# A change to a kernel

A Trainium2 kernel in raw Bass. Each change is traced through the code before it is run; then its result is given, and at the end why.

## The inputs

From the reference program:

~~~python
kernel_name = 'mk_decoder_preln_d1_seqx_r4_41ae4d'
~~~

The reference program's inputs, by name, type and shape:

~~~text
x: float32 [8, 512, 256]
ctx_1024: float32 [8, 64, 256]
mask_SxS2_ik1: int32 [512, 64]
L0_attn_w_q: float32 [16, 64, 256]
L0_attn_w_k: float32 [16, 64, 256]
L0_attn_w_v: float32 [16, 64, 256]
L0_attn_w_o: float32 [1024, 256]
L0_xattn_Wq: float32 [256, 256]
L0_xattn_bq: float32 [256]
L0_xattn_Wk: float32 [256, 256]
L0_xattn_bk: float32 [256]
L0_xattn_Wv: float32 [256, 256]
L0_xattn_bv: float32 [256]
L0_ffn_w1_w: float32 [1024, 256]
L0_ffn_w1_s: float32 [1024]
L0_ffn_w2_w: float32 [1024, 256]
L0_ffn_w2_s: float32 [1024]
L0_ffn_h1_w: float32 [1024, 1024]
L0_ffn_h1_s: float32 [1024]
L0_ffn_h2_w: float32 [1024, 1024]
L0_ffn_h2_s: float32 [1024]
L0_ffn_w3_w: float32 [256, 1024]
L0_ffn_w3_s: float32 [256]
~~~

## The kernel

This version passes the check below. Parts that the changes do not touch are left out, as marked.

~~~python
import concourse.bass as bass
from concourse import mybir
from contextlib import ExitStack
B, T, C, H = 8, 512, 256, 16
NT = 4
NEG = -1e30
EPS = 1e-5
NG, NP = B * H, B * H // 2
class Waits:
    def __init__(self, e):
        self.e, self.at = e, {}
    def wait_ge(self, sem, n):
# ... lines 13 to 36 stand in the diff
    o += [("consts",), ("ln", 0, 0), ("xload", 1), ("xk", 0), ("xk", 1), ("xt", 0, 0), ("xq", 0)]
    o += [("xv", w) for w in range(4)]
    j = 5
    for n, kind in ((0, "xs"), (2, "xe"), (2, "xpt"), (1, "xo"), (0, "ln"), (1, "xt"), (6, None)):
        for _ in range(n):
            o.append(("piece", j))
            j += 1
            if j == 9:
                o.append(("flag", 2))
        if kind in ("ln", "xt"):
            o.append((kind, 0, 1))
# ... lines 48 to 50 left out
    beside = {("w", 7): (("xt", 0),), ("h", 0): (("xq",),), ("h", 1): (("xs",), ("xe",)), ("h", 3): (("xpt",),),
# ... lines 52 to 95 left out
def program(nc, A, out):
    RMAX = bass.bass_isa.ReduceOp.max
    f32, f32r, i32 = mybir.dt.float32, mybir.dt.float32r, mybir.dt.int32
    ACT, ALU, AX = mybir.ActivationFunctionType, mybir.AluOpType, mybir.AxisListType
    root = ExitStack()
    x1_d = nc.dram_tensor("x1_scratch", (B, T, C), f32, kind="Internal").ap()
    x2_d = nc.dram_tensor("x2_scratch", (B, T, C), f32, kind="Internal").ap()
    h_d = nc.dram_tensor("h_scratch", (B, 8, 128, T), f32, kind="Internal").ap()
    x_in = A["x"].rearrange("b (t p) c -> b p t c", p=128)
    x1_v = x1_d.rearrange("b (t p) c -> b p t c", p=128)
    x2_v = x2_d.rearrange("b (t p) c -> b p t c", p=128)
    out_v = out.rearrange("b (t p) c -> b p t c", p=128)
    def sem(name):
        return root.enter_context(nc.semaphore(name))
    def sbf(cx, name, shape, dt=f32):
# ... lines 111 to 138 stand in the diff
    s1c = sbf(root, "s1c", [128, 4, 8])
    s3b = sbf(root, "s3b", [128, 256])
    hw = sbf(root, "hw", [128, 2, 8, 1024], f32r)
    rmax = [sbf(root, f"rmax{i}", [128, 16]) for i in range(2)]
    flag = [sbf(root, f"flag{i}", [128, 2]) for i in range(3)]
    XWq = sbf(root, "XWq", [128, 2, 2, 256], f32r)
    kT = sbf(root, "kT", [128, 2, 2, 512], f32r)
    vT = sbf(root, "vT", [128, 4, 2, 256], f32r)
    bqk = sbf(root, "bqk", [128, 2, 2])
    m01 = sbf(root, "m01", [128, 256])
    mneg = sbf(root, "mneg", [128, 256])
    xs = [sbf(root, f"xs{i}", [128, NT, 256]) for i in range(2)]
# ... lines 151 to 154 left out
    sf = sbf(root, "sf0", [128, 4, 64])
    pf = [sbf(root, f"pf{i}", [128, 4, 128]) for i in range(2)]
    pT = sbf(root, "pT0", [128, 2, 512], f32r)
    sm = sbf(root, "sm0", [128, NT, 9])
    st = sbf(root, "st0", [128, 12])
    gt = [sbf(root, f"gt{i}", [128, 512]) for i in range(2)]
    go = sbf(root, "go", [128, 1024])
    stg = sbf(root, "stg", [128, 1024])
    cx = ExitStack()
    XWk = sbf(cx, "XWk", [128, 2, 2, 256], f32r)
    XWv = sbf(cx, "XWv", [128, 2, 2, 256], f32r)
    ctr = sbf(cx, "ctr", [128, 2, 2, 512], f32r)
# ... lines 167 to 181 stand in the diff
    s_T, s_pthi, s_ptlo = sem("s_T"), sem("s_pthi"), sem("s_ptlo")
    s_av, s_ytmp, s_y = sem("s_av"), sem("s_ytmp"), sem("s_y")
    s_yhi, s_ylo = sem("s_yhi"), sem("s_ylo")
    s_o, s_xacc = sem("s_o"), sem("s_xacc")
    flat = lambda w, i: w[:, i, :, :].rearrange("p k f -> p (k f)")
    own = (slice(0, 64), slice(64, 128))
    OFF = {0: 0, 1: 512, 3: 896, 2: 1024}
# ... lines 189 to 203 stand in the diff
        kind = item[0]
        if kind == "xt":
            return s_xlo, 2 * item[1] + item[2] + 1
        if kind in "kq":
# ... lines 208 to 217 stand in the diff
            e.matmul(dst, whi, xlo, start=False, stop=False)
            return e.matmul(dst, wlo, xhi, start=False, stop=last)
        def beside(item):
            kind, bank = item[0], psum[Gbank[item]]
            if item in before:
                w.wait_ge(*side_done(before[item]))
            if kind == "xt":
                _, b, j = item
                w.wait_ge(s_const, 2)
                w.wait_ge(s_ln, 4 * b + 4)
                for t in range(NT):
                    m = e.transpose(bank[:, t * 128:t * 128 + 128], xn[:, t, j * 128:j * 128 + 128], ident[:, :])
                m.then_inc(s_xnT, 1)
            elif kind in "kq":
                P = item[1]
                b, fs = P // 8, slice(P % 8 * 128, P % 8 * 128 + 128)
                W, X = (Wk if kind == "k" else Wq), XTb[b % 2]
                w.wait_ge(s_alo, K_W if kind == "k" else Q_W)
                w.wait_ge(s_xlo, xT_done(b))
                for c in range(2):
                    m = mm3(bank[:, :], W[:, 0, c, fs], W[:, 1, c, fs], X[:, 0, c, :], X[:, 1, c, :], c == 0, c == 1)
                m.then_inc(s_qk, 1)
            elif kind == "v":
                _, Hf, t = item
                b, hh = divmod(Hf, 2)
                X, ts, fs = XTb[b % 2], slice(t * 128, t * 128 + 128), slice(hh * 512, hh * 512 + 512)
                w.wait_ge(s_alo, V_W)
                w.wait_ge(s_xlo, xT_done(b))
                for c in range(2):
# ... lines 247 to 252 stand in the diff
                w.wait_ge(s_ylo, 2 * Qr + 2)
                for t in (2 * tt, 2 * tt + 1):
                    o, ts = bank[:, t % 2 * 256:t % 2 * 256 + 256], slice(t * 128, t * 128 + 128)
                    for i in range(2):
                        P = 2 * Qr + i
# ... lines 258 to 332 stand in the diff
                _, b, j = item
# ... lines 334 to 347 stand in the diff
                w.wait_ge(s_av, 8 * (Hf - 1))
# ... lines 349 to 378 stand in the diff
        beside(("xt", 0, 1))
        beside(("k", 0))
        piece(2)
        piece(3)
        beside(("q", 0))
        piece(4)
        piece(5)
# ... lines 386 to 413 stand in the diff
        def piece(j):
# ... lines 415 to 428 stand in the diff
            w.wait_ge(s_ln, 4 * b + 1)
            for t in range(NT):
                m = e.bn_aggr(small[:, t, 6:8], small[:, t, 0:6])
            m.then_inc(s_ln, 1)
            w.wait_ge(s_ln, 4 * b + 2)
            e.tensor_scalar(small[:, :, 8:9], small[:, :, 7:8], EPS, None, ALU.add).then_inc(s_ln, 1)
        def ln_norm(b, t0):
# ... lines 436 to 442 stand in the diff
        def beside(item):
            kind, bank = item[0], psum[Gbank[item]]
            if kind == "xt":
                _, b, j = item
                w.wait_ge(s_xhi, 2 * b + j + 1)
# ... lines 448 to 495 stand in the diff
        ln_norm(0, 0)
        ln_norm(0, 2)
        piece(0)
        piece(1)
        beside(("xt", 0, 0))
        beside(("xt", 0, 1))
        beside(("k", 0))
        piece(2)
        piece(3)
        beside(("q", 0))
        piece(4)
        piece(5)
# ... lines 508 to 563 stand in the diff
            if P >= 4:
                w.wait_ge(s_o, 2 * ((P - 4) // 2) + 2)
# ... lines 566 to 577 stand in the diff
                        pattern=[[-1, 128]], channel_multiplier=1).then_inc(s_const, 1)
# ... lines 579 to 615 stand in the diff
    O2 = later_order()
    nth = {}
    for item in O2:
        nth[item] = len([i for i in nth if i[0] == item[0]])
    s_ld2 = [sem(f"s_ld2_{k}") for k in range(6)]
    s_hi2, s_lo2v, s_lo2p = sem("s_hi2"), sem("s_lo2v"), sem("s_lo2p")
    s_cld = [sem(f"s_cld{k}") for k in range(5)]
    s_m01, s_pz = sem("s_m01"), sem("s_pz")
    s_xs = [sem("s_xs0"), sem("s_xs1")]
    s_ln2, s_rstd2 = sem("s_ln2"), sem("s_rstd2")
# ... lines 626 to 679 left out
    for item in O2:
        if item[0] == "w":
            F += [("g", *item[1:]), ("u", *item[1:])]
        elif item[0] in ("h", "gh", "gout"):
            F.append(item)
        elif item[0] in ("xk", "xv", "xs", "xpt"):
            Xi.append(item)
        elif item[0] in ("xt", "xq", "xo"):
# ... lines 688 to 723 left out
    def pe_rest(e, w):
# ... lines 725 to 744 left out
        for item in O2:
# ... lines 746 to 839 left out
            elif kind == "gout":
                b, tt = a
# ... lines 842 to 856 left out
    def act_rest(e, w):
        def copy(dst, src):
            return e.activation(dst, src, ACT.Copy)
        for item in O2:
            kind, *a = item
            if kind == "piece":
                src, hi, lo, tile, k, _ = pieces[a[0]]
                w.wait_ge(s_ld2[k], ld_at[a[0]])
                copy(hi, tile).then_inc(s_hi2, 1)
            elif kind == "xk":
                w.wait_ge(s_xkf, a[0] + 1)
                copy(kT[:, 0, a[0], :], qf[a[0]][:, :]).then_inc(s_xkhi, 1)
            elif kind == "xv":
                w.wait_ge(s_xvf, a[0] + 1)
                copy(vT[:, a[0], 0, :], qf[a[0] % 2][:, 0:256]).then_inc(s_xvhi, 1)
            elif kind == "xt":
                b, which = a
                for j in range(2):
# ... lines 875 to 879 left out
                    copy(XTs[:, 0, j, :], bank2[(*item, j)][:, :]).then_inc(s_x2hi, 1)
            elif kind == "xq":
                b = a[0]
                for m in range(2):
                    w.wait_ge(s_xqf, 2 * b + m + 1)
                    w.wait_ge(s_xS, b)
                    copy(qT[:, 0, m, :], qf[m][:, :]).then_inc(s_xqhi, 1)
            elif kind == "xe":
# ... lines 888 to 892 left out
                for t in range(4):
                    i = e.activation(pf[b % 2][:, t, o:o + 64], sf[:, t, :], ACT.Exp, bias=st[:, t:t + 1], scale=1.0,
                                     accum_out=st[:, 4 + t:5 + t])
                i.then_inc(s_xe, 1)
            elif kind == "xpt":
# ... lines 898 to 900 left out
                copy(pT[:, 0, :], bank2[item][:, :]).then_inc(s_xphi, 1)
            elif kind == "w":
# ... lines 903 to 910 left out
                e.activation(gt[n % 2][:, :], bank2["g", b, m][:, :], ACT.Silu,
                             scale=s1c[:, 0, m:m + 1]).then_inc(s_silu, 1)
                if m not in POOL_HI:
# ... lines 914 to 920 left out
                    copy(Hb[:, 0, m, :], gt[n % 2][:, :]).then_inc(s_hhi[1], 1)
            elif kind == "h":
# ... lines 923 to 929 left out
                e.activation(go_[n % 2], bank2[item][:, :], ACT.Gelu, scale=s1c[:, 2, m:m + 1]).then_inc(s_gelu, 1)
            elif kind == "w3":
                w.wait_ge(s_wl3[a[0]], 16)
                w.wait_ge(s_xS, B)
                w.wait_ge(s_xo, 2 * B)
                copy(w3f[0][:, a[0] * 1024:a[0] * 1024 + 1024], stage3[a[0]]).then_inc(s_w3hi, 1)
            elif kind == "wsplit":
                m = a[0]
                w.wait_ge(s_wl3[m % 2], 16 * (m // 2 + 2))
                w.wait_ge(s_hid, 8 * (B - 1) + m + 1)
                copy(hw[:, 0, m, :], stage3[m % 2]).then_inc(s_w3hi, 1)
            elif kind == "gh":
# ... lines 942 to 945 left out
                if n < 2:
                    w.wait_ge(s_hlo, 8 * B)
                e.activation(gt[n % 2][:, :], bank2[item][:, :], ACT.Gelu,
                             scale=s1c[:, 3, m:m + 1]).then_inc(s_gelu2, 1)
# ... lines 950 to 952 left out
                else:
                    w.wait_ge(s_hid, 8 * B)
                copy(Hb[:, 0, m, :], gt[n % 2][:, :]).then_inc(s_ghi, 1)
    def dve_rest(e, w):
        def minus(dst, x, y):
            return e.tensor_tensor(dst, x, y.bitcast(f32), ALU.subtract)
# ... lines 959 to 964 left out
        for item in O2:
            kind, *a = item
            if kind == "piece":
                src, hi, lo, tile, k, on = pieces[a[0]]
                if on == "v":
                    w.wait_ge(s_hi2, a[0] + 1)
                    minus(lo, tile, hi).then_inc(s_lo2v, 1)
# ... lines 972 to 974 left out
            elif kind == "consts":
# ... lines 976 to 978 left out
                e.tensor_scalar(mneg[:, :], m01[:, :], 1.0, 1e9, ALU.subtract, ALU.mult).then_inc(s_m01, 1)
            elif kind == "ln":
                b, which = a
                at, x = ln_at(b, which), xs[0 if which or not b else 1]
# ... lines 983 to 991 left out
                w.wait_ge(s_ln2, at + 1)
# ... lines 993 to 995 left out
                w.wait_ge(s_ln2, at + 2)
                e.tensor_scalar(sm[:, :, 8:9], sm[:, :, 7:8], EPS, None, ALU.add).then_inc(s_ln2, 1)
# ... lines 998 to 1002 left out
            elif kind == "xk":
# ... lines 1004 to 1009 left out
                e.tensor_scalar(qf[m][:, :], bank2[item][:, :], bqk[:, 1, m:m + 1], None, ALU.add).then_inc(s_xkf, 1)
                w.wait_ge(s_xkhi, m + 1)
                minus(kT[:, 1, m, :], qf[m][:, :], kT[:, 0, m, :]).then_inc(s_xklo, 1)
            elif kind == "xv":
# ... lines 1014 to 1018 left out
                e.tensor_tensor(qf[i % 2][:, 0:256], bank2[item][:, 0:256], bvb, ALU.add).then_inc(s_xvf, 1)
                w.wait_ge(s_xvhi, i + 1)
                minus(vT[:, i, 1, :], qf[i % 2][:, 0:256], vT[:, i, 0, :]).then_inc(s_xvlo, 1)
            elif kind == "xt":
                b, which = a
                for j in range(2):
                    w.wait_ge(s_x2hi, xt_at(b, which) - 1 + j)
                    minus(XTs[:, 1, j, :], bank2[(*item, j)][:, :], XTs[:, 0, j, :]).then_inc(s_x2lo, 1)
            elif kind == "xq":
                b = a[0]
                for m in range(2):
# ... lines 1030 to 1035 left out
                    e.tensor_scalar(qf[m][:, :], bank2[(*item, m)][:, :], bqk[:, 0, m:m + 1], None,
                                    ALU.add).then_inc(s_xqf, 1)
            elif kind == "xs":
# ... lines 1039 to 1043 left out
                e.tensor_tensor(s4, bank2[item][:, 0:256], m01[:, :], ALU.mult).then_inc(s_xmask, 1)
                w.wait_ge(s_xmask, 3 * b + 1)
                e.tensor_tensor(s4, s4, mneg[:, :], ALU.add).then_inc(s_xmask, 1)
                w.wait_ge(s_xmask, 3 * b + 2)
                w.wait_ge(s_xn, 4 * b)
                e.tensor_reduce(st[:, 0:4], sf[:, :, :], AX.X, ALU.max, negate=True).then_inc(s_xmask, 1)
            elif kind == "xe":
                w.wait_ge(s_xe, a[0] + 1)
                e.reciprocal(st[:, 8:12], st[:, 4:8]).then_inc(s_xr, 1)
            elif kind == "xpt":
                w.wait_ge(s_xphi, a[0] + 1)
                minus(pT[:, 1, :], bank2[item][:, :], pT[:, 0, :]).then_inc(s_xplo, 1)
            elif kind == "xo":
                b = a[0]
                w.wait_ge(s_xs[0], 16 * (b + 2))
                for tt in range(2):
                    xv = xs[0][:, 2 * tt:2 * tt + 2, :].rearrange("p t c -> p (t c)")
                    w.wait_ge(s_xo, 2 * b + tt + 1)
                    e.tensor_tensor(xv, xv, bank2[(*item, tt)][:, :], ALU.add).then_inc(s_xacc2, 1)
            elif kind == "w":
# ... lines 1064 to 1069 left out
                e.scalar_tensor_tensor(g[:, :], bank2["u", b, m][:, :], s1c[:, 1, m:m + 1], g[:, :], ALU.mult,
                                       ALU.mult).then_inc(s_h, 1)
                w.wait_ge(*hhi_at(b, m))
                minus(Hb[:, 1, m, :], g[:, :], Hb[:, 0, m, :]).then_inc(s_hlo, 1)
            elif kind == "flag":
                i = 1 if a[0] == 1 else 0
                w.wait_ge(s_rest, seen[2])
                e.tensor_reduce(flag[a[0]][:, 0:1], rmax[i][:, 0:seen[i]], AX.X, ALU.max).then_inc(s_rest, 1)
# ... lines 1078 to 1084 left out
            elif kind == "w3":
                cs = slice(a[0] * 1024, a[0] * 1024 + 1024)
                w.wait_ge(s_w3hi, a[0] + 1)
                minus(w3f[1][:, cs], stage3[a[0]], w3f[0][:, cs]).then_inc(s_w3lo, 1)
            elif kind == "wsplit":
                m = a[0]
                w.wait_ge(s_w3hi, m + 3)
                minus(hw[:, 1, m, :], stage3[m % 2], hw[:, 0, m, :]).then_inc(s_w3lo, 1)
            elif kind == "gsplit":
                b, m = a
                w.wait_ge(s_h2hi, 8 * b + m + 1)
                minus(Gb[1][:, m, :], hl[m % 4], Gb[0][:, m, :]).then_inc(s_h2lo, 1)
            elif kind == "gh":
# ... lines 1098 to 1100 left out
                minus(Hb[:, 1, m, :], gt[n % 2][:, :], Hb[:, 0, m, :]).then_inc(s_glo, 1)
            elif kind == "gout":
                b, tt = a
# ... lines 1104 to 1107 left out
                w.wait_ge(s_final[tt], 16 * b)
                if b == 0:
                    w.wait_ge(s_x2T, 4 * B)
                e.tensor_tensor(o[:, 0:256], bank[:, 0:256], s3b[:, :], ALU.mult)
                e.tensor_tensor(o[:, 256:512], bank[:, 256:512], s3b[:, :], ALU.mult).then_inc(s_fs, 1)
# ... lines 1113 to 1115 left out
                e.tensor_tensor(o, o, xv, ALU.add).then_inc(s_fs, 1)
    def pool_rest(e, w):
# ... lines 1118 to 1121 left out
        for item in O2:
            kind, *a = item
            if kind == "piece":
                src, hi, lo, tile, k, on = pieces[a[0]]
                if on == "p":
                    w.wait_ge(s_hi2, a[0] + 1)
                    e.tensor_tensor(lo, tile, hi.bitcast(f32), ALU.subtract).then_inc(s_lo2p, 1)
# ... lines 1129 to 1134 left out
            elif kind == "xq":
                b = a[0]
                for m in range(2):
                    w.wait_ge(s_xqhi, 2 * b + m + 1)
                    e.tensor_tensor(qT[:, 1, m, :], qf[m][:, :], qT[:, 0, m, :].bitcast(f32),
                                    ALU.subtract).then_inc(s_xqlo, 1)
            elif kind == "xe":
# ... lines 1142 to 1144 left out
                for t in range(4):
                    p = pf[b % 2][:, t, o:o + 64]
                    e.tensor_scalar(p, p, st[:, 8 + t:9 + t], 1.0, ALU.mult, ALU.mult).then_inc(s_xn, 1)
# ... lines 1148 to 1153 left out
            elif kind == "w":
                b, m = a
                n = 8 * b + m
                if m in POOL_HI:
# ... lines 1158 to 1164 left out
                    e.tensor_scalar(Hb[:, 0, m, :], gt[n % 2][:, :], 1.0, 1.0, ALU.mult,
                                    ALU.mult).then_inc(s_hhi[0], 1)
            elif kind == "gsplit":
# ... lines 1168 to 1171 left out
                else:
                    w.wait_ge(s_gu, 16 * B)
                e.tensor_scalar(Gb[0][:, m, :], hl[m % 4], 1.0, 1.0, ALU.mult, ALU.mult).then_inc(s_h2hi, 1)
    def sp_rest(e, w):
        for item in O2:
            kind, *a = item
            if kind == "xload":
# ... lines 1179 to 1182 left out
                w.wait_ge(s_x1st[b % 2], 16 * (b // 2 + 1))
                e.dma_start(xs[i][:, :, :], x1_v[b]).then_inc(s_xs[i], 16)
            elif kind == "piece":
                src, hi, lo, tile, k, _ = pieces[a[0]]
# ... lines 1187 to 1195 left out
            elif kind == "xpt":
# ... lines 1197 to 1202 left out
                e.dma_start(xs[0][:, :, :], x1_v[b]).then_inc(s_xs[0], 16)
# ... lines 1204 to 1218 left out
            elif kind == "w3":
# ... lines 1220 to 1222 left out
                else:
                    w.wait_ge(s_ln2, ln_at(B - 1, 1) + 4)
                    w.wait_ge(s_x2st, 16 * B)
# ... lines 1226 to 1230 left out
            elif kind == "gfetch":
                b, m = a
                n = 8 * b + m
                if n < 4:
                    w.wait_ge(s_xqlo, 2 * B)
                    w.wait_ge(s_xpT, B)
# ... lines 1237 to 1247 left out
            elif kind == "gout":
                b, tt = a
# ... lines 1250 to 1332 left out
~~~

## The check

Each version is built for the chip and then run in the instruction-level simulator with its race detector on. The run must end, and the outputs must be finite and agree with the reference within bounds. A version can fail by a data race, a semaphore race, a deadlock, NaN or inf, wrong values, a read of memory that it has not written, or a refusal by the build. The simulator fills memory that was never written with NaN and refuses most reads of bytes that still belong to an earlier tile.

## Change 1, to the kernel above

~~~diff
--- before.py
+++ after.py
@@ -13,24 +13,25 @@
         if n > self.at.get(sem.name, 0):
             self.at[sem.name] = n
             self.e.wait_ge(sem, n)
-def side_work(g, pos):
-    P, a = divmod(g, 2)
-    b, p = divmod(P, 8)
+def beside_pair(p):
+    b, q = divmod(p, 8)
     out = []
-    if a == 0 and p == 4 and b + 1 < B:
-        out.append(("xt", b + 1, pos))
-    if a == 0 and P + 1 < NP:
-        out.append(("qk"[1 - pos], P + 1))
-    if g == 0:
-        out.append(("v", 0, 1 + pos))
-    if g == 1 and pos == 0:
-        out.append(("v", 0, 3))
-    if a == 1 and pos == 0 and P // 4 + 1 < 2 * B:
-        out.append(("v", P // 4 + 1, p % 4))
-    if pos == 1 and g % 4 == 2 and g >= 6:
-        out.append(("o", (g - 6) // 4, 0))
-    if pos == 1 and g % 4 == 3 and g >= 6:
-        out.append(("o", (g - 7) // 4, 1))
+    if p + 1 < NP:
+        out.append(("k", p + 1))
+    if 2 <= p < NP + 2:
+        out.append(("av", 2 * (p - 2) + 1))
+    if p + 1 < NP:
+        out.append(("q", p + 1))
+    if p == 0:
+        out += [("v", 0, t) for t in (1, 2, 3)]
+    if p // 4 + 1 < 2 * B and p < NP:
+        out.append(("v", p // 4 + 1, p % 4))
+    if 1 <= p < NP + 1:
+        out.append(("av", 2 * (p - 1)))
+    if b + 1 < B and q in (2, 3):
+        out.append(("xt", b + 1, q - 2))
+    if p >= 3:
+        out.append(("o", (p - 3) // 2, (p - 3) % 2))
     return out
 def later_order():
     o = [("xload", 0)] + [("piece", j) for j in range(5)]
@@ -111,28 +112,26 @@
         return cx.enter_context(nc.sbuf_tensor(name, shape, dt))
     psum = [root.enter_context(nc.psum_tensor(f"bank{i}", [128, 512], f32)) for i in range(8)]
     ident = sbf(root, "ident", [128, 128])
-    identr = sbf(root, "identr", [128, 128], f32r)
     half = sbf(root, "half", [128, NT])
     cx = ExitStack()
-    cmask = sbf(cx, "cmask", [128, 128])
-    cmaskr = sbf(cx, "cmaskr", [128, 128], f32r)
+    cmask = sbf(cx, "cmask", [128, 512])
     Wq = sbf(cx, "Wq", [128, 2, 2, 1024], f32r)
     Wk = sbf(cx, "Wk", [128, 2, 2, 1024], f32r)
     Wv = sbf(cx, "Wv", [128, 2, 2, 1024], f32r)
     Wo = sbf(cx, "Wo", [128, 2, 8, 256], f32r)
     XTb = [sbf(cx, f"XT{i}", [128, 2, 2, 512], f32r) for i in range(2)]
-    Kb = [sbf(cx, f"K{i}", [128, 2, 2, 512], f32r) for i in range(2)]
+    Kb = [sbf(cx, f"K{i}", [128, 2, 512], f32r) for i in range(2)]
     Qb = [sbf(cx, f"Q{i}", [128, 2, 512], f32r) for i in range(2)]
     Vb = [sbf(cx, f"V{i}", [128, NT, 4, 256], f32r) for i in range(2)]
-    Pb = [sbf(cx, f"P{i}", [128, 1280]) for i in range(2)]
+    Pb = [sbf(cx, f"P{i}", [128, 2, 1280]) for i in range(2)]
     PTb = [sbf(cx, f"PT{i}", [128, 2, 1280], f32r) for i in range(2)]
     Yb = [sbf(cx, f"Y{i}", [128, 2, 512], f32r) for i in range(4)]
     Yf = sbf(cx, "Yf0", [128, 512])
     ytmp = sbf(cx, "ytmp", [128, 512])
-    xb = [sbf(cx, f"x{i}", [128, NT, 256]) for i in range(2)]
+    xb = [sbf(cx, f"x{i}", [128, NT, 256]) for i in range(3)]
     xn = sbf(cx, "xn", [128, NT, 256])
     small = sbf(cx, "lnsmall", [128, NT, 9])
-    stats = [sbf(cx, f"stats{i}", [128, 12]) for i in range(4)]
+    stats = [sbf(cx, f"stats{i}", [128, 24]) for i in range(4)]
     cx.close()
     w1 = sbf(root, "w1", [128, 2, 2, 1024], f32r)
     w2 = sbf(root, "w2", [128, 2, 2, 1024], f32r)
@@ -167,15 +166,14 @@
     more = [sbf(cx, f"stage{i}", [128, 1024]) for i in range(4)]
     cx.close()
     Hb = sbf(root, "Hb", [128, 2, 8, 512], f32r)
-    s_const, s_identr = sem("s_const"), sem("s_identr")
-    s_xld = [sem("s_xld0"), sem("s_xld1")]
+    s_const = sem("s_const")
+    s_xld = [sem(f"s_xld{k}") for k in range(3)]
     s_x1st = [sem("s_x1st0"), sem("s_x1st1")]
-    s_ald = [sem(f"s_ald{k}") for k in range(3)]
+    s_ald = [sem(f"s_ald{k}") for k in range(4)]
     s_ahi, s_alo = sem("s_ahi"), sem("s_alo")
     s_ln, s_rstd = sem("s_ln"), sem("s_rstd")
     s_xnT, s_xhi, s_xlo = sem("s_xnT"), sem("s_xhi"), sem("s_xlo")
     s_qk, s_qkhi, s_qklo = sem("s_qk"), sem("s_qkhi"), sem("s_qklo")
-    s_kswap = [sem("s_kswap0"), sem("s_kswap1")]
     s_v, s_vhi, s_vlo = sem("s_v"), sem("s_vhi"), sem("s_vlo")
     s_S, s_max, s_exp = sem("s_S"), sem("s_max"), sem("s_exp")
     s_recip, s_norm = sem("s_recip"), sem("s_norm")
@@ -189,15 +187,14 @@
     POFF = {3: 0, 2: 512, 1: 896, 0: 1152}
     GROUPS = [[2], [1, 3], [0]]
     apieces = []
-    atiles = [Pb[0][:, 0:1024], Pb[1][:, 0:1024], xb[1][:, :, :].rearrange("p t c -> p (t c)")]
+    atiles = [Pb[i // 2][:, i % 2, 0:1024] for i in range(4)]
     for name, W, scale in (("wk", Wk, 1.0), ("wq", Wq, 0.125), ("wv", Wv, 1.0), ("wo", Wo, 1.0)):
         for c in range(2):
             cs = slice(c * 1024, c * 1024 + 1024)
             apieces.append((A[name][:, cs], flat(W, 0)[:, cs], flat(W, 1)[:, cs], scale))
     K_W, Q_W, V_W, O_W = 2, 4, 6, 8
     first = [("xt", 0, 0), ("xt", 0, 1), ("k", 0), ("q", 0), ("v", 0, 0)]
-    side = first + [i for g in range(NG + 2) for pos in (0, 1) for i in side_work(g, pos)]
-    side += [("o", 31, 0), ("o", 31, 1)][len([i for i in side if i[0] == "o" and i[1] == 31]):]
+    side = first + [i for p in range(NP + 3) for i in beside_pair(p)]
     Gbank = {item: 6 + n % 2 for n, item in enumerate(side)}
     before = {item: side[n - 2] for n, item in enumerate(side) if n >= 2}
     def side_done(item):
@@ -208,10 +205,19 @@
             return s_qklo, 2 * item[1] + 1 + (kind == "q")
         if kind == "v":
             return s_vlo, 4 * item[1] + item[2] + 1
+        if kind == "av":
+            return s_y, item[1] + 1
         return s_xacc, 2 * item[1] + item[2] + 1
     def xT_done(b):
         return 2 * b + 2
-    SD = {3: 1, 2: 2, 1: 3, 0: 4}
+    def at_S(P, i):
+        return 4 * P + 4 - i
+    def at_exp(P, i, a):
+        return 8 * P + 2 * (3 - i) + a + 1
+    def at_norm(P, i, a):
+        return 8 * P + (2 * a + 4 - i if i >= 2 else 4 + 2 * a + 2 - i)
+    def Sbank(P, i, a):
+        return psum[2 * ((3 - i) % 2) + a]
     def pe_attention(e, w):
         def mm3(dst, whi, wlo, xhi, xlo, first, last):
             e.matmul(dst, whi, xhi, start=first, stop=False)
@@ -247,6 +253,20 @@
                     m = mm3(bank[:, :], X[:, 0, c, ts], X[:, 1, c, ts], Wv[:, 0, c, fs], Wv[:, 1, c, fs],
                             c == 0, c == 1)
                 m.then_inc(s_v, 1)
+            elif kind == "av":
+                g = item[1]
+                P, a = divmod(g, 2)
+                Hf = P // 4
+                V, PT = Vb[Hf % 2], PTb[g % 2]
+                w.wait_ge(s_vlo, 4 * Hf + 4)
+                w.wait_ge(s_ptlo, 3 * g + 3)
+                n = 0
+                for j in range(4):
+                    for part in range(2):
+                        n += 1
+                        m = e.matmul(bank[:, 128 * j:512], V[:, j, P % 4, a * 128:a * 128 + 128],
+                                     PT[:, part, OFF[j]:OFF[j] + 512 - 128 * j], start=n == 1, stop=n == 8)
+                m.then_inc(s_av, 1)
             else:
                 _, Qr, tt = item
                 w.wait_ge(s_alo, O_W)
@@ -258,75 +278,69 @@
                         Y = Yb[P % 4]
                         m = mm3(o, Y[:, 0, ts], Y[:, 1, ts], Wo[:, 0, P % 8, :], Wo[:, 1, P % 8, :], i == 0, i == 1)
                 m.then_inc(s_o, 1)
-        def scores(g, i):
-            P, a = divmod(g, 2)
-            k = 4 * g + 3 - i
-            bank, n, qs = psum[k % 3], 128 * (i + 1), slice(i * 128, i * 128 + 128)
+        def scores(P, i):
+            n, qs = 128 * (i + 1), slice(i * 128, i * 128 + 128)
             Q, K = Qb[P % 2], Kb[P % 2]
             w.wait_ge(s_qklo, 2 * P + 2)
-            w.wait_ge(s_kswap[P % 2], 32 * (P // 2 + 1))
-            w.wait_ge(s_exp, k - 2)
-            for o in range(2):
-                e.matmul(bank[:, 0:n], Q[:, a, qs], K[:, o, a, 0:n], start=o == 0, stop=False)
-            w.wait_ge(s_identr, 2)
-            e.matmul(bank[:, n - 128:n], identr[:, :], cmaskr[:, :], start=False, stop=True).then_inc(s_S, 1)
+            w.wait_ge(s_max, 2 * at_S(P, i) - 4)
+            for k, (x, y) in enumerate(((0, 0), (0, 1), (1, 0))):
+                for a in range(2):
+                    m = e.matmul(Sbank(P, i, a)[:, 0:n], Q[own[a], x, qs], K[own[a], y, 0:n], start=k == 0,
+                                 stop=k == 2)
+            m.then_inc(s_S, 1)
         def transposes(g, u):
             k = 3 * g + u
-            bank, Pt, at = psum[3 + k % 2], Pb[g % 2], 0
+            bank, Pt, at = psum[4 + k % 2], Pb[g // 2 % 2][:, g % 2, :], 0
             w.wait_ge(s_ptlo, k - 1)
             for j in GROUPS[u]:
                 for i in range(j, 4):
-                    w.wait_ge(s_norm, 4 * g + SD[i])
+                    w.wait_ge(s_norm, at_norm(g // 2, i, g % 2))
                     m = e.transpose(bank[:, at:at + 128], Pt[:, POFF[i] + j * 128:POFF[i] + j * 128 + 128],
                                     ident[:, :])
                     at += 128
             m.then_inc(s_T, 1)
-        def av(g):
-            P, a = divmod(g, 2)
-            Hf = P // 4
-            bank, V, PT = psum[5], Vb[Hf % 2], PTb[g % 2]
-            w.wait_ge(s_vlo, 4 * Hf + 4)
-            w.wait_ge(s_y, g)
-            w.wait_ge(s_ptlo, 3 * g + 3)
-            n = 0
-            for j in range(4):
-                for part in range(2):
-                    n += 1
-                    m = e.matmul(bank[:, 128 * j:512], V[:, j, P % 4, a * 128:a * 128 + 128],
-                                 PT[:, part, OFF[j]:OFF[j] + 512 - 128 * j], start=n == 1, stop=n == 8)
-            m.then_inc(s_av, 1)
         for item in first:
             beside(item)
-        for g in range(NG + 2):
-            cur, prev = g < NG, 1 <= g <= NG
-            if prev:
-                transposes(g - 1, 0)
-            if cur:
-                scores(g, 3)
-            if g >= 2:
-                av(g - 2)
-            if cur:
-                scores(g, 2)
-                scores(g, 1)
-            if prev:
-                transposes(g - 1, 1)
-            for item in side_work(g, 0):
+        for p in range(NP + 3):
+            cur, prev = p < NP, 1 <= p <= NP
+            todo = {i: [s for s in beside_pair(p) if s[0] in i] for i in ("k", "av", "q", "v", "xt", "o")}
+            late = [s for s in todo["av"] if s[1] % 2]
+            early = [s for s in todo["av"] if s[1] % 2 == 0]
+            if cur:
+                scores(p, 3)
+            if prev:
+                transposes(2 * p - 2, 0)
+            for item in todo["k"] + late:
                 beside(item)
             if cur:
-                scores(g, 0)
-            if prev:
-                transposes(g - 1, 2)
-            for item in side_work(g, 1):
+                scores(p, 2)
+            if prev:
+                transposes(2 * p - 2, 1)
+            for item in todo["q"]:
                 beside(item)
-        for item in [i for i in side[-2:] if i[:2] == ("o", 31) and i not in side_work(NG, 1) + side_work(NG + 1, 1)]:
-            beside(item)
+            if prev:
+                transposes(2 * p - 2, 2)
+            if cur:
+                scores(p, 1)
+            for item in todo["v"] + early:
+                beside(item)
+            if prev:
+                transposes(2 * p - 1, 0)
+            if cur:
+                scores(p, 0)
+            if prev:
+                transposes(2 * p - 1, 1)
+            for item in todo["xt"] + todo["o"]:
+                beside(item)
+            if prev:
+                transposes(2 * p - 1, 2)
     def act_attention(e, w):
         def copy(dst, src, scale=1.0):
             return e.activation(dst, src, ACT.Copy, scale=scale)
         def piece(j):
             src, hi, lo, scale = apieces[j]
-            w.wait_ge(s_ald[j % 3], 16 * (j // 3 + 1))
-            copy(hi, atiles[j % 3], scale).then_inc(s_ahi, 1)
+            w.wait_ge(s_ald[j % 4], 16 * (j // 4 + 1))
+            copy(hi, atiles[j % 4], scale).then_inc(s_ahi, 1)
         def beside(item):
             kind, bank = item[0], psum[Gbank[item]]
             if kind == "xt":
@@ -334,14 +348,13 @@
                 w.wait_ge(s_xnT, 2 * b + j + 1)
                 if b >= 2:
                     w.wait_ge(s_qk, 16 * (b - 1))
+                    w.wait_ge(s_v, 8 * (b - 1))
                 copy(XTb[b % 2][:, 0, j, :], bank[:, :]).then_inc(s_xhi, 1)
             elif kind in "kq":
                 P = item[1]
                 w.wait_ge(s_qk, 2 * P + 1 + (kind == "q"))
-                w.wait_ge(s_S, 8 * (P - 1))
-                T1 = Kb[P % 2][:, 0] if kind == "k" else Qb[P % 2][:, :, :]
-                copy(T1[own[0], 0, :], bank[own[0], :])
-                copy(T1[own[1], 1, :], bank[own[1], :]).then_inc(s_qkhi, 1)
+                w.wait_ge(s_S, 4 * (P - 1))
+                copy((Kb if kind == "k" else Qb)[P % 2][:, 0, :], bank[:, :]).then_inc(s_qkhi, 1)
             elif kind == "v":
                 _, Hf, t = item
                 w.wait_ge(s_v, 4 * Hf + t + 1)
@@ -349,30 +362,25 @@
                 v4 = Vb[Hf % 2][:, t, :, :].rearrange("p q (s d) -> p q s d", d=64)
                 src = bank[:, :].rearrange("p (q a d) -> p q a d", q=4, a=2)
                 copy(v4[:, :, 0:4:3, :], src).then_inc(s_vhi, 1)
-        def exp(g, i):
-            k = 4 * g + 3 - i
-            n, Pt, st_ = 128 * (i + 1), Pb[g % 2], stats[g % 4]
-            w.wait_ge(s_max, k + 1)
-            w.wait_ge(s_T, 3 * (g - 1))
-            if g < 2:
-                w.wait_ge(s_alo, 7 + g)
-            e.activation(Pt[:, POFF[i]:POFF[i] + n], psum[k % 3][:, 0:n], ACT.Exp, bias=st_[:, i:i + 1], scale=1.0,
-                         accum_out=st_[:, 4 + i:5 + i]).then_inc(s_exp, 1)
+            elif kind == "av":
+                g = item[1]
+                main, other = own[g % 2], own[1 - g % 2]
+                w.wait_ge(s_av, g + 1)
+                w.wait_ge(s_y, g)
+                copy(ytmp[main, :], bank[other, :]).then_inc(s_ytmp, 1)
+        def exp(P, i, a):
+            n, st_ = 128 * (i + 1), stats[P % 4]
+            k = 2 * (3 - i) + a
+            p = Pb[P % 2][:, a, POFF[i]:POFF[i] + n]
+            w.wait_ge(s_max, at_exp(P, i, a))
+            e.activation(p, p, ACT.Exp, bias=st_[:, k:k + 1], scale=-1.0,
+                         accum_out=st_[:, 8 + k:9 + k]).then_inc(s_exp, 1)
         def pt_high(g, u):
             k = 3 * g + u
             at, base = 128 * sum(4 - j for j in GROUPS[u]), OFF[GROUPS[u][0]]
             w.wait_ge(s_T, k + 1)
             w.wait_ge(s_av, g - 1)
-            copy(PTb[g % 2][:, 0, base:base + at], psum[3 + k % 2][:, 0:at]).then_inc(s_pthi, 1)
-        def y_other(g):
-            main, other = (own[0], own[1]) if g % 2 == 0 else (own[1], own[0])
-            w.wait_ge(s_av, g + 1)
-            w.wait_ge(s_y, g)
-            copy(ytmp[main, :], psum[5][other, :]).then_inc(s_ytmp, 1)
-        w.wait_ge(s_const, 2)
-        copy(identr[:, :], ident[:, :]).then_inc(s_identr, 1)
-        w.wait_ge(s_const, 5)
-        copy(cmaskr[:, :], cmask[:, :]).then_inc(s_identr, 1)
+            copy(PTb[g % 2][:, 0, base:base + at], psum[4 + k % 2][:, 0:at]).then_inc(s_pthi, 1)
         piece(0)
         piece(1)
         beside(("xt", 0, 0))
@@ -386,28 +394,46 @@
         beside(("v", 0, 0))
         piece(6)
         piece(7)
-        for g in range(NG + 2):
-            cur, prev = g < NG, 1 <= g <= NG
-            if prev:
-                pt_high(g - 1, 0)
-            if g >= 2:
-                y_other(g - 2)
-            if cur:
-                exp(g, 3)
-            if prev:
-                pt_high(g - 1, 1)
-            if cur:
-                exp(g, 2)
-            for item in side_work(g, 0):
+        for p in range(NP + 3):
+            cur, prev = p < NP, 1 <= p <= NP
+            todo = {i: [s for s in beside_pair(p) if s[0] in i] for i in ("k", "av", "q", "v", "xt")}
+            late = [s for s in todo["av"] if s[1] % 2]
+            early = [s for s in todo["av"] if s[1] % 2 == 0]
+            if prev:
+                pt_high(2 * p - 2, 0)
+            if cur:
+                exp(p, 3, 0)
+            for item in todo["k"]:
                 beside(item)
             if cur:
-                exp(g, 1)
-            if prev:
-                pt_high(g - 1, 2)
-            for item in side_work(g, 1):
+                exp(p, 3, 1)
+            for item in late:
                 beside(item)
-            if cur:
-                exp(g, 0)
+            if prev:
+                pt_high(2 * p - 2, 1)
+            if cur:
+                exp(p, 2, 0)
+                exp(p, 2, 1)
+            for item in todo["q"]:
+                beside(item)
+            if prev:
+                pt_high(2 * p - 2, 2)
+            if cur:
+                exp(p, 1, 0)
+                exp(p, 1, 1)
+            for item in todo["v"] + early:
+                beside(item)
+            if prev:
+                pt_high(2 * p - 1, 0)
+            if cur:
+                exp(p, 0, 0)
+                exp(p, 0, 1)
+            if prev:
+                pt_high(2 * p - 1, 1)
+            for item in todo["xt"]:
+                beside(item)
+            if prev:
+                pt_high(2 * p - 1, 2)
     def dve_attention(e, w):
         def minus(dst, a, b):
             return e.tensor_tensor(dst, a, b.bitcast(f32), ALU.subtract)
@@ -415,14 +441,14 @@
             src, hi, lo, scale = apieces[j]
             w.wait_ge(s_ahi, j + 1)
             if scale != 1.0:
-                m = e.scalar_tensor_tensor(lo, atiles[j % 3], scale, hi.bitcast(f32), ALU.mult, ALU.subtract)
+                m = e.scalar_tensor_tensor(lo, atiles[j % 4], scale, hi.bitcast(f32), ALU.mult, ALU.subtract)
             else:
-                m = minus(lo, atiles[j % 3], hi)
+                m = minus(lo, atiles[j % 4], hi)
             m.then_inc(s_alo, 1)
         def ln_sums(b, t0):
-            w.wait_ge(s_xld[b % 2], 16 * (b // 2 + 1))
+            w.wait_ge(s_xld[b % 3], 16 * (b // 3 + 1))
             for t in range(t0, t0 + 2):
-                m = e.bn_stats(small[:, t, 0:6], xb[b % 2][:, t, :])
+                m = e.bn_stats(small[:, t, 0:6], xb[b % 3][:, t, :])
             if t0:
                 m.then_inc(s_ln, 1)
         def ln_scale(b):
@@ -436,7 +462,7 @@
             w.wait_ge(s_rstd, b + 1)
             w.wait_ge(s_xnT, 2 * b)
             for t in range(t0, t0 + 2):
-                m = e.tensor_scalar(xn[:, t, :], xb[b % 2][:, t, :], small[:, t, 6:7], small[:, t, 8:9],
+                m = e.tensor_scalar(xn[:, t, :], xb[b % 3][:, t, :], small[:, t, 6:7], small[:, t, 8:9],
                                     ALU.subtract, ALU.mult)
             if t0:
                 m.then_inc(s_ln, 1)
@@ -448,48 +474,50 @@
                 minus(XTb[b % 2][:, 1, j, :], bank[:, :], XTb[b % 2][:, 0, j, :]).then_inc(s_xlo, 1)
             elif kind in "kq":
                 P = item[1]
+                T1 = (Kb if kind == "k" else Qb)[P % 2]
                 w.wait_ge(s_qkhi, 2 * P + 1 + (kind == "q"))
-                if kind == "k" and P >= 2:
-                    w.wait_ge(s_kswap[P % 2], 32 * (P // 2))
-                T1 = Kb[P % 2][:, 0] if kind == "k" else Qb[P % 2][:, :, :]
-                minus(T1[own[1], 0, :], bank[own[0], :], T1[own[0], 0, :])
-                minus(T1[own[0], 1, :], bank[own[1], :], T1[own[1], 1, :]).then_inc(s_qklo, 1)
+                minus(T1[:, 1, :], bank[:, :], T1[:, 0, :]).then_inc(s_qklo, 1)
             elif kind == "v":
                 _, Hf, t = item
                 w.wait_ge(s_vhi, 4 * Hf + t + 1)
                 v4 = Vb[Hf % 2][:, t, :, :].rearrange("p q (s d) -> p q s d", d=64)
                 src = bank[:, :].rearrange("p (q a d) -> p q a d", q=4, a=2)
                 minus(v4[:, :, 1:3, :], src, v4[:, :, 0:4:3, :]).then_inc(s_vlo, 1)
+            elif kind == "av":
+                g = item[1]
+                main = own[g % 2]
+                w.wait_ge(s_ytmp, g + 1)
+                w.wait_ge(s_ylo, g // 2)
+                e.tensor_tensor(Yf[main, :], bank[main, :], ytmp[main, :], ALU.add).then_inc(s_y, 1)
             else:
                 _, Qr, tt = item
                 b = Qr // 4
-                xt = xb[b % 2][:, 2 * tt:2 * tt + 2, :].rearrange("p t c -> p (t c)")
+                xt = xb[b % 3][:, 2 * tt:2 * tt + 2, :].rearrange("p t c -> p (t c)")
                 w.wait_ge(s_o, 2 * Qr + tt + 1)
                 w.wait_ge(s_ln, 4 * b + 4)
                 if Qr % 4:
                     w.wait_ge(s_xacc, 2 * Qr + tt - 1)
                 e.tensor_tensor(xt, xt, bank[:, :], ALU.add).then_inc(s_xacc, 1)
-        def row_max(g, i):
-            k = 4 * g + 3 - i
-            w.wait_ge(s_S, k + 1)
-            w.wait_ge(s_norm, 4 * (g - 3))
-            e.tensor_reduce(stats[g % 4][:, i:i + 1], psum[k % 3][:, 0:128 * (i + 1)], AX.X, ALU.max,
-                            negate=True).then_inc(s_max, 1)
-        def recip(g, i0):
-            st_ = stats[g % 4]
-            w.wait_ge(s_exp, 4 * g + SD[i0])
-            e.reciprocal(st_[:, 8 + i0:10 + i0], st_[:, 4 + i0:6 + i0]).then_inc(s_recip, 1)
+        def row_max(P, i, a):
+            n, k = 128 * (i + 1), 2 * (3 - i) + a
+            w.wait_ge(s_S, at_S(P, i))
+            w.wait_ge(s_norm, 8 * (P - 3))
+            w.wait_ge(s_T, 6 * (P - 1))
+            w.wait_ge(s_const, 5)
+            if P < 2:
+                w.wait_ge(s_alo, 2 * P + a + 5)
+            e.tensor_tensor_reduce(Pb[P % 2][:, a, POFF[i]:POFF[i] + n], Sbank(P, i, a)[:, 0:n], cmask[:, 512 - n:512],
+                                   -1.0, 3.0e38, ALU.add, ALU.min, stats[P % 4][:, k:k + 1]).then_inc(s_max, 1)
+        def recip(P, i0):
+            st_, k = stats[P % 4], 0 if i0 == 2 else 4
+            w.wait_ge(s_exp, at_exp(P, i0, 1))
+            e.reciprocal(st_[:, 16 + k:20 + k], st_[:, 8 + k:12 + k]).then_inc(s_recip, 1)
         def pt_low(g, u):
             k = 3 * g + u
             at, base = 128 * sum(4 - j for j in GROUPS[u]), OFF[GROUPS[u][0]]
             PT = PTb[g % 2]
             w.wait_ge(s_pthi, k + 1)
-            minus(PT[:, 1, base:base + at], psum[3 + k % 2][:, 0:at], PT[:, 0, base:base + at]).then_inc(s_ptlo, 1)
-        def y_sum(g):
-            main = own[g % 2]
-            w.wait_ge(s_ytmp, g + 1)
-            w.wait_ge(s_ylo, g // 2)
-            e.tensor_tensor(Yf[main, :], psum[5][main, :], ytmp[main, :], ALU.add).then_inc(s_y, 1)
+            minus(PT[:, 1, base:base + at], psum[4 + k % 2][:, 0:at], PT[:, 0, base:base + at]).then_inc(s_ptlo, 1)
         ln_sums(0, 0)
         ln_sums(0, 2)
         ln_scale(0)
@@ -508,56 +536,72 @@
         beside(("v", 0, 0))
         piece(6)
         piece(7)
-        for g in range(NG + 2):
-            cur, prev = g < NG, 1 <= g <= NG
-            b, h = divmod(g, H)
+        for p in range(NP + 3):
+            cur, prev = p < NP, 1 <= p <= NP
+            b, q = divmod(p, 8)
             ahead = b + 1 < B
-            if prev:
-                recip(g - 1, 0)
-                pt_low(g - 1, 0)
-            if ahead and h == 8:
+            todo = {i: [s for s in beside_pair(p) if s[0] in i] for i in ("k", "av", "q", "v", "xt", "o")}
+            late = [s for s in todo["av"] if s[1] % 2]
+            early = [s for s in todo["av"] if s[1] % 2 == 0]
+            if cur:
+                row_max(p, 3, 0)
+            if prev:
+                pt_low(2 * p - 2, 0)
+            if cur:
+                row_max(p, 3, 1)
+            for item in todo["k"] + late:
+                beside(item)
+            if cur:
+                row_max(p, 2, 0)
+                row_max(p, 2, 1)
+            if prev:
+                pt_low(2 * p - 2, 1)
+            for item in todo["q"]:
+                beside(item)
+            if cur:
+                recip(p, 2)
+            if prev:
+                pt_low(2 * p - 2, 2)
+            if cur:
+                row_max(p, 1, 0)
+                row_max(p, 1, 1)
+            if ahead and q == 1:
+                ln_sums(b + 1, 0)
+                ln_sums(b + 1, 2)
+            for item in todo["v"] + early:
+                beside(item)
+            if ahead and q == 1:
+                ln_scale(b + 1)
+            if prev:
+                pt_low(2 * p - 1, 0)
+            if cur:
+                row_max(p, 0, 0)
+                row_max(p, 0, 1)
+            if ahead and q == 2:
+                ln_norm(b + 1, 0)
                 ln_norm(b + 1, 2)
-            if cur:
-                row_max(g, 3)
-            if g >= 2:
-                y_sum(g - 2)
-            if cur:
-                row_max(g, 2)
-                row_max(g, 1)
-            if prev:
-                pt_low(g - 1, 1)
-            if cur:
-                recip(g, 2)
-            for item in side_work(g, 0):
+            if prev:
+                pt_low(2 * p - 1, 1)
+            if cur:
+                recip(p, 0)
+            for item in todo["xt"] + todo["o"]:
                 beside(item)
-            if ahead and h == 6:
-                ln_sums(b + 1, 0)
-            if ahead and h == 7:
-                ln_scale(b + 1)
-            if cur:
-                row_max(g, 0)
-            if prev:
-                pt_low(g - 1, 2)
-            for item in side_work(g, 1):
-                beside(item)
-            if ahead and h == 6:
-                ln_sums(b + 1, 2)
-            if ahead and h == 7:
-                ln_norm(b + 1, 0)
-        for item in [i for i in side[-2:] if i[:2] == ("o", 31) and i not in side_work(NG, 1) + side_work(NG + 1, 1)]:
-            beside(item)
+            if prev:
+                pt_low(2 * p - 1, 2)
     def pool_attention(e, w):
         def rstd(b):
             w.wait_ge(s_ln, 4 * b + 3)
             w.wait_ge(s_const, 3)
             e.tensor_tensor(small[:, :, 8:9], small[:, :, 8:9], half[:, :].rearrange("p (t o) -> p t o", o=1),
                             ALU.pow).then_inc(s_rstd, 1)
-        def normalise(g, i0):
-            Pt, st_ = Pb[g % 2], stats[g % 4]
-            w.wait_ge(s_recip, 2 * g + 1 + (i0 == 0))
-            for i in (i0 + 1, i0):
-                p = Pt[:, POFF[i]:POFF[i] + 128 * (i + 1)]
-                e.tensor_scalar(p, p, st_[:, 8 + i:9 + i], 1.0, ALU.mult, ALU.mult).then_inc(s_norm, 1)
+        def normalise(P, i0):
+            st_ = stats[P % 4]
+            w.wait_ge(s_recip, 2 * P + 1 + (i0 == 0))
+            for a in range(2):
+                for i in (i0 + 1, i0):
+                    k = 16 + 2 * (3 - i) + a
+                    p = Pb[P % 2][:, a, POFF[i]:POFF[i] + 128 * (i + 1)]
+                    e.tensor_scalar(p, p, st_[:, k:k + 1], 1.0, ALU.mult, ALU.mult).then_inc(s_norm, 1)
         def y_split(P):
             Y = Yb[P % 4]
             w.wait_ge(s_y, 2 * P + 2)
@@ -566,12 +610,6 @@
             e.tensor_scalar(Y[:, 0, :], Yf[:, :], 1.0, 1.0, ALU.mult, ALU.mult).then_inc(s_yhi, 1)
             w.wait_ge(s_yhi, P + 1)
             e.tensor_tensor(Y[:, 1, :], Yf[:, :], Y[:, 0, :].bitcast(f32), ALU.subtract).then_inc(s_ylo, 1)
-        def swap(P):
-            K = Kb[P % 2]
-            w.wait_ge(s_qklo, 2 * P + 1)
-            w.wait_ge(s_S, 8 * (P - 1))
-            for a in range(2):
-                e.dma_start(K[own[1 - a], 1], K[own[a], 0]).then_inc(s_kswap[P % 2], 16)
         e.memset(ident[:, :], 0.0).then_inc(s_const, 1)
         w.wait_ge(s_const, 1)
         e.affine_select(out=ident[:, :], in_=ident[:, :], compare_op=ALU.not_equal, fill=1.0, base=0,
@@ -579,37 +617,34 @@
         e.memset(half[:, :], -0.5).then_inc(s_const, 1)
         e.memset(cmask[:, :], 0.0).then_inc(s_const, 1)
         w.wait_ge(s_const, 4)
-        e.affine_select(out=cmask[:, :], in_=cmask[:, :], compare_op=ALU.is_ge, fill=NEG, base=0,
+        e.affine_select(out=cmask[:, 384:512], in_=cmask[:, 384:512], compare_op=ALU.is_ge, fill=NEG, base=0,
                         pattern=[[-1, 128]], channel_multiplier=1).then_inc(s_const, 1)
         rstd(0)
-        swap(0)
-        for g in range(NG + 2):
-            b, h = divmod(g, H)
-            if 1 <= g <= NG:
-                normalise(g - 1, 0)
-            if g >= 2 and g % 2 == 1:
-                y_split((g - 2) // 2)
-            if g < NG:
-                normalise(g, 2)
-            if b + 1 < B and h == 7:
+        for p in range(NP + 3):
+            b, q = divmod(p, 8)
+            if 1 <= p <= NP:
+                normalise(p - 1, 0)
+            if 2 <= p < NP + 2:
+                y_split(p - 2)
+            if p < NP:
+                normalise(p, 2)
+            if b + 1 < B and q == 1:
                 rstd(b + 1)
-            if g % 2 == 0 and g // 2 + 1 < NP:
-                swap(g // 2 + 1)
     def sp_attention(e, w):
         def piece(j):
-            w.wait_ge(s_alo, j - 2)
-            e.dma_start(atiles[j % 3], apieces[j][0]).then_inc(s_ald[j % 3], 16)
+            w.wait_ge(s_alo, j - 3)
+            e.dma_start(atiles[j % 4], apieces[j][0]).then_inc(s_ald[j % 4], 16)
         e.dma_start(xb[0][:, :, :], x_in[0]).then_inc(s_xld[0], 16)
         for j in range(8):
             piece(j)
-        w.wait_ge(s_alo, 6)
-        e.dma_start(xb[1][:, :, :], x_in[1]).then_inc(s_xld[1], 16)
+        for b in (1, 2):
+            e.dma_start(xb[b][:, :, :], x_in[b]).then_inc(s_xld[b], 16)
         for b in range(B):
             w.wait_ge(s_xacc, 8 * b + 8)
-            e.dma_start(x1_v[b], xb[b % 2][:, :, :]).then_inc(s_x1st[b % 2], 16)
-            if b + 2 < B:
+            e.dma_start(x1_v[b], xb[b % 3][:, :, :]).then_inc(s_x1st[b % 2], 16)
+            if b + 3 < B:
                 w.wait_ge(s_x1st[b % 2], 16 * (b // 2 + 1))
-                e.dma_start(xb[b % 2][:, :, :], x_in[b + 2]).then_inc(s_xld[b % 2], 16)
+                e.dma_start(xb[b % 3][:, :, :], x_in[b + 3]).then_inc(s_xld[b % 3], 16)
     def attention_over(w):
         w.wait_ge(s_xacc, 8 * B)
         w.wait_ge(s_x1st[(B - 1) % 2], 16 * ((B + 1) // 2))
~~~

### Trace

1. Hunks in order.
 - `side_work` is replaced by `beside_pair(p)`, which has a new item kind `("av", g)`.
 - Buffers: `identr`, `cmaskr` dropped; `cmask` is 512 wide; `Kb` halves; `Pb` doubles; `xb` has three buffers; `stats` has 24 columns.
 - Semaphores: `s_identr`, `s_kswap` go; `s_xld` has 3, `s_ald` has 4.
 - `atiles` move into `Pb`; `side`, `Gbank`, `before` are rebuilt; `at_S`, `at_exp`, `at_norm`, `Sbank` are new.
 - TensorE: `av` becomes a side item on banks 6/7; `scores(P, i)` uses 64-row operands on banks 0 to 3; transposes use 4/5; a per-pair loop uses `todo`, `late`, `early`.
 - ScalarE, VectorE: the same loop shape; `exp` works in place on `Pb`; `row_max` is a `tensor_tensor_reduce`.
 - GpSimd: the swap DMAs go, normalise is per pair. Sync: four piece tiles, three x buffers.

2. Space. Attention scope, bytes per partition: cmask 2048, four weights 65536, XT 16384, K 8192, Q 8192, V 32768, P 20480, PT 20480, Y 16384, Yf and ytmp 4096, xb 12288, xn 4096, small 144, stats 384. That is 211472, and ident 512 plus half 16 give 212000. The Trainium skill's SBUF page puts the usable size at about 208 KiB, 212992. About 990 bytes remain for padding, so this fits unless unseen lines allocate more.

3. Does the new softmax arithmetic hold? `row_max` passes scale -1.0, initial value 3.0e38, `ALU.add`, `ALU.min`. Read as scaled sum with a running min, it writes -(S+mask) into `Pb` and -max into `stats`. `exp` uses `scale=-1.0` and that bias, giving exp(S+mask-max). The masked part is 1e30, below 3e38. `cmask[:, 512 - n:512]` puts the triangle on the last 128 columns. There is one PSUM input and one SBUF input, which is legal on VectorE.

4. Score bank reuse. `w.wait_ge(s_max, 2 * at_S(P, i) - 4)`: for P=0, i=1, at_S is 3 and the wait is 2, which is both row maxima of i=3, the earlier user of banks 0/1. For P=1, i=3 it is 6, through i=1 of pair 0. The two row tiles a=0 and a=1 write different banks. Only the last matmul increments `s_S`; the TensorE page says matmuls complete in program order, so that one count covers both heads.

5. `Pb` as staging. Tile 2P+a last holds piece 4+2P+a, and `w.wait_ge(s_alo, 2 * P + a + 5)` covers it. A piece load waits `s_alo >= j-3`, the end of piece j-4. Reuse of `Pb[P % 2]` waits `s_T >= 6(P-1)`, all transposes through pair P-2. These counts agree.

6. x buffers. Batch 0's last output item is at p=10, after which xb[0] is refilled with batch 3; `ln_sums(3)` comes at p=17. Stores of batches 5 and 7 can share `s_x1st[1]`, but `attention_over` waits for the full 64. Nothing is lost there.

7. Side order and the `before` chain. `side` starts xt00 (bank 6), xt01 (7), k0 (6), q0 (7), v(0,0) (6). For p=0 `beside_pair` gives k1, q1, v(0,1), v(0,2), v(0,3), v(1,0), since `p // 4 + 1` is 1 and `p % 4` is 0. There is no av, xt or o yet. So the indices are k1=5, q1=6, v(0,1)=7, v(0,2)=8, v(0,3)=9, v(1,0)=10. Hence `before[("v",1,0)] = side[8] = ("v",0,2)`.

8. Does the loop issue in that same order? The lists come from
 `todo = {i: [s for s in beside_pair(p) if s[0] in i] for i in ("k", "av", "q", "v", "xt", "o")}`.
 Here `i` is a string, so `s[0] in i` is a substring test. For i="k", "q", "v", "xt" and "o" only the like-named kind matches. For i="av" the kind "av" matches, but "v" is also a substring of "av". So `todo["av"]` at p=0 is [v(0,1), v(0,2), v(0,3), v(1,0)].

9. Splitting that list: `late = [s for s in todo["av"] if s[1] % 2]`. For a v item `s[1]` is Hf, so late = [v(1,0)] and early = [v(0,1), v(0,2), v(0,3)]. ScalarE and VectorE build the same lists. Every v item is therefore issued twice from the loop, and v(1,0) moves ahead of q1 and of Hf 0's remaining tiles.

10. TensorE at p=0: `scores(0, 3)`, no transposes, then `todo["k"] + late` runs k1 and then v(1,0). The v(1,0) call begins with
 `if item in before: w.wait_ge(*side_done(before[item]))`.
 `side_done(("v",0,2))` returns `s_vlo, 4 * item[1] + item[2] + 1`, so TensorE waits for `s_vlo >= 3`. Could `Waits` skip this? It skips only a value already waited for on `s_vlo`. Earlier items have predecessors xt, k or q: v(0,0) waits on k0, and k1 waits on `side[3]`, q0, both on `s_qklo`. No `s_vlo` wait has been made, so this one is emitted.

11. Can `s_vlo` reach 3 without TensorE? It is incremented only by VectorE's `minus(v4[:, :, 1:3, :], ...)` in the v branch. The v(0,0) call before the loop gives 1. VectorE's next v item is its own late v(1,0), which waits `s_vhi >= 5`. ScalarE's late v(1,0) waits `s_v >= 5`, and `s_v` comes from TensorE's v matmuls, of which one has been issued. VectorE meanwhile finishes row_max(3,0), row_max(3,1) and k1, then stops. TensorE issues v(0,1) only in `todo["v"] + early`, after the blocked instruction. The wait closes on itself.

12. Does any other engine offer an escape? GpSimd waits in `normalise(0, 2)` for `s_recip`, from VectorE behind its stop. Sync waits for `s_xacc >= 8`. Neither increments `s_v`, `s_vhi` or `s_vlo`.

13. Could something be reported sooner? Step 2's space fits on the printed lines, and the operands of step 3 are legal as far as the Trainium skill states. It does not say whether the reduce's argument order is right; that remains a small chance of a build refusal. The accesses before the stop, among them pieces, xt, k0, q0, v(0,0), the first scores and k1, are ordered by the waits that stand in front of them in the code. The duplicated v items would later corrupt `s_v` counts, but execution never gets there.

14. Weighing. The substring match puts v(1,0) on TensorE before v(0,1) and v(0,2), behind a wait that only they can satisfy. It happens in the first loop trip on every schedule, so it ranks above the possible refusal. The forecast is a run that never ends.

Verdict before the run: it deadlocks (chance of passing: 2 in 100).

### Result

The version deadlocked.

~~~text
DeadlockException: Deadlock detected!
simulate(): machine quiescent with 76 timeline(s) still parked — deadlock:
  core 0 I-10084: parked on SemWait { wait: SyncWait { sync_type: semaphore, id: 122, ant_name: Some("s_vlo"), wait_mode: sem_ge_imm, wait_value: Some(3), wait_reg: None }, receive_overhead_ns: 29 }
  core 0 I-10101: p
~~~

## Trying a fix

Steps 8 to 11 found this: I-10084 is parked on `s_vlo` for 3, the wait of step 10. The message is cut at I-10101. All three `todo` lines need equality in place of the substring test. A second deadlock, not in the trace, lies behind it. At p=4 `beside_pair` gives ("v", 2, 0), for which ScalarE waits `s_av >= 8 * (Hf - 1)`, that is 8. The eighth product, g=7, is the late item of p=5 and needs `pt_high(7, u)`, which ScalarE issues after the blocked copy. `Vb` really is still in use, so the wait has to stay. The patch brings the v items for `Hf` 1 and up one trip later, which `beside_pair` supplies to every engine that issues them.

~~~diff
--- before.py
+++ after.py
@@ -25,6 +25,6 @@
     if p == 0:
         out += [("v", 0, t) for t in (1, 2, 3)]
-    if p // 4 + 1 < 2 * B and p < NP:
-        out.append(("v", p // 4 + 1, p % 4))
+    if 1 <= p and (p - 1) // 4 + 1 < 2 * B:
+        out.append(("v", (p - 1) // 4 + 1, (p - 1) % 4))
     if 1 <= p < NP + 1:
         out.append(("av", 2 * (p - 1)))
@@ -304,5 +304,5 @@
         for p in range(NP + 3):
             cur, prev = p < NP, 1 <= p <= NP
-            todo = {i: [s for s in beside_pair(p) if s[0] in i] for i in ("k", "av", "q", "v", "xt", "o")}
+            todo = {i: [s for s in beside_pair(p) if s[0] == i] for i in ("k", "av", "q", "v", "xt", "o")}
             late = [s for s in todo["av"] if s[1] % 2]
             early = [s for s in todo["av"] if s[1] % 2 == 0]
@@ -397,5 +397,5 @@
         for p in range(NP + 3):
             cur, prev = p < NP, 1 <= p <= NP
-            todo = {i: [s for s in beside_pair(p) if s[0] in i] for i in ("k", "av", "q", "v", "xt")}
+            todo = {i: [s for s in beside_pair(p) if s[0] == i] for i in ("k", "av", "q", "v", "xt")}
             late = [s for s in todo["av"] if s[1] % 2]
             early = [s for s in todo["av"] if s[1] % 2 == 0]
@@ -541,5 +541,5 @@
             b, q = divmod(p, 8)
             ahead = b + 1 < B
-            todo = {i: [s for s in beside_pair(p) if s[0] in i] for i in ("k", "av", "q", "v", "xt", "o")}
+            todo = {i: [s for s in beside_pair(p) if s[0] == i] for i in ("k", "av", "q", "v", "xt", "o")}
             late = [s for s in todo["av"] if s[1] % 2]
             early = [s for s in todo["av"] if s[1] % 2 == 0]
~~~

Each item is now issued once, in the order of `side`. For `Hf` 2 the first v item falls at p=5, after the late g=7, and the last at p=8, before g=16 at p=9; `Hf` 15 ends at p=60. The `XTb` waits still hold. No space changes. What remains is the meaning of the reduce's scale and initial value, and left-out lines behind the stores that share `s_x1st[1]`. A pass is likelier than not. Chance of passing: 72 in 100.

The patched version passed the check.

The run confirms that the two mends together end the deadlock and give right values; the patched version was not run on a chip. No run tested equality alone, so the second deadlock, at p=4, rests on the code and is not proven. The patch cures the fault and adds no wait. It gives up one trip of lead for the v items of `Hf` 1 and up, and keeps the rest of the change.

## Why change 1 failed

The rule comes from the code: a wait must not need work that stands behind it in its own engine's program, directly or through other engines. Both cycles break it. Before the change, the loops over `g` on TensorE, ScalarE and VectorE took their side items straight from `side_work`, with no filter by kind, and at g=9 `av(7)` came before v(2,0). A chip would hang too, as the Trainium skill's page on debugging hangs describes for unsatisfiable waits.

The trace in hindsight. Steps 8 to 11 decided it, and they hold. The trace missed the second cycle, at p=4 through `w.wait_ge(s_av, 8 * (Hf - 1))`. The duplicated v items of steps 9 and 13 are gone from the patched version. The argument order of `tensor_tensor_reduce` and the spare bytes were open doubts; the patched version keeps both and passes, which settles them for the builder and the simulator. Step 2 rested partly on unseen allocations.

To carry over. When a change sorts scheduled items by kind, evaluate the filter on every pair of kind strings, and compare the resulting issue order with the list from which the bank-reuse waits are computed. Also check that each buffer-reuse wait is met by work issued earlier.
